# Transformer layer with differential causal attention and a Hadamard-folded gated feed-forward block

A Trainium2 kernel in Tile, and a series of changes to it. Each change is traced through the code, then its result is given.

The kernel runs 96 attention units, 24 for each of four head groups, through one software pipeline: step k computes scores and exponentials of unit k, and later steps combine the two maps, transpose them through DRAM, multiply by the values, project the result and add it into `acc`. TensorE writes PSUM through three two-bank `sc` slots and two one-bank `o` slots, VectorE and ScalarE empty them, and GpSimd takes the inverse square roots and issues several loads. The lists `before`, `mid`, `between` and `after` weave the projections, the folding of the feed-forward weights and the generator `ffn_pieces` into those steps. The semaphore waits for a tile's data and slot follow from the order in which the code writes and reads each tile, so the place of a call in the step loop decides what it reads and which slot it waits for.

## The inputs

The reference program's inputs, by name, type and shape:

~~~text
L0_attn_hidden_states: float32 [1, 2048, 256]
L0_attn_Wqkv_w: float32 [4096, 256]
L0_attn_Wqkv_b: float32 [4096]
L0_attn_lambda_q1: float32 [128]
L0_attn_lambda_k1: float32 [128]
L0_attn_lambda_q2: float32 [128]
L0_attn_lambda_k2: float32 [128]
L0_attn_subln_w: float32 [256]
L0_attn_out_w: float32 [256, 2048]
L0_attn_out_b: float32 [256]
L0_ffn_SU_ug: float32 [256]
L0_ffn_SU_dp: float32 [1024]
L0_ffn_Wscale_ug: float32 [2048]
L0_ffn_Wscale_dp: float32 [256]
L0_ffn_W_up: float32 [1024, 256]
L0_ffn_W_gate: float32 [1024, 256]
L0_ffn_W_down: float32 [256, 1024]
~~~

## The kernel

This version passes the check below.

~~~python
import math
from contextlib import ExitStack
import concourse.bass as bass
import concourse.tile as tile
from concourse import mybir
from concourse.bass import ts
from concourse.masks import make_causal_mask, make_identity
from concourse._compat import with_exitstack
F32 = mybir.dt.float32
AF = mybir.ActivationFunctionType
ALU = mybir.AluOpType
AX = mybir.AxisListType
PSUM = bass.MemoryType.PSUM
P = 128
S = 2048
HID = 256
H = 16
KV = 8
D = 128
NPAIR = H // 2
NG = KV // 2
INTER = 1024
NT = S // P
NB = S // 512
NFC = INTER // P
NS = S // 256
EPS = 1e-5
LAMBDA_INIT = 0.8 - 0.6 * math.exp(-0.3 * 1)
SCALE = D ** (-0.5)
LAG = 3
MASKED = -1e30
LOWEST = -3e38
C_QKB = 0
C_SUBLN = 24
C_SUUG = 26
C_SUDP = 28
C_WSUG = 36
NCOL = 52
@with_exitstack
def kernel_body(
    ctx: ExitStack,
    tc: tile.TileContext,
    x: bass.AP,
    wqkvT: bass.AP,
    vbias: bass.AP,
    lams: bass.AP,
    outwT: bass.AP,
    outb: bass.AP,
    cols: bass.AP,
    wscale_dp: bass.AP,
    wupT: bass.AP,
    wgateT: bass.AP,
    wdownT: bass.AP,
    had: bass.AP,
    out: bass.AP,
):
    nc = tc.nc
    const = ctx.enter_context(tc.tile_pool(name="const", bufs=1))
    ident = const.tile([P, P], F32, name="ident")
    make_identity(nc, ident)
    hadm = const.tile([P, P], F32, name="hadm")
    make_causal_mask(nc, hadm, MASKED)
    mask = const.tile([P, 64], F32, name="mask")
    for p in range(2):
        nc.gpsimd.tensor_copy(mask[ts(p, 64), :], hadm[ts(p, 64), ts(p, 64)])
    mhalf = const.tile([P, 4], F32, name="mhalf")
    nc.gpsimd.memset(mhalf, -0.5)
    colv = const.tile([P, NCOL], F32, name="colv")
    outb_bc = const.tile([P, HID], F32, name="outb_bc")
    nlam = const.tile([P, 1], F32, name="nlam")
    acc = const.tile([P, NT, HID], F32, name="acc")
    def rstd_of(pool, src, n, tag):
        st = pool.tile([P, 4, 6], F32, tag="st" + tag, name="st" + tag)
        mv = pool.tile([P, 4, 2], F32, tag="mv" + tag, name="mv" + tag)
        for t in range(n):
            nc.vector.bn_stats(st[:, t, :], src[t] if isinstance(src, list) else src[:, t, :])
            nc.vector.bn_aggr(mv[:, t, :], st[:, t, :])
        ve = pool.tile([P, 4], F32, tag="ve" + tag, name="ve" + tag)
        nc.vector.tensor_scalar(ve[:, :n], mv[:, :n, 1], EPS, None, ALU.add)
        rstd = pool.tile([P, 4], F32, tag="rs" + tag, name="rs" + tag)
        nc.gpsimd.tensor_tensor(rstd[:, :n], ve[:, :n], mhalf[:, :n], ALU.pow)
        return mv, rstd
    def normalise(dst, src, mv, rstd, t):
        nc.vector.tensor_scalar(
            dst, src, mv[:, t, 0:1], rstd[:, t : t + 1], ALU.subtract, ALU.mult
        )
    x4 = x.rearrange("(b t p) d -> b p t d", p=P, t=4)
    x2 = x.rearrange("(b t s q) d -> b s q t d", t=2, s=2, q=64)
    outv = out.rearrange("(b t s q) d -> b s q t d", t=2, s=2, q=64)
    with ExitStack() as actx:
        ep = actx.enter_context(tc.tile_pool(name="ep", bufs=3))
        op = actx.enter_context(tc.tile_pool(name="op", bufs=2))
        sm = actx.enter_context(tc.tile_pool(name="sm", bufs=4))
        wop = actx.enter_context(tc.tile_pool(name="wop", bufs=1))
        qkp = actx.enter_context(tc.tile_pool(name="qkp", bufs=1))
        dram = actx.enter_context(tc.tile_pool(name="dram", bufs=4, space=bass.MemoryType.DRAM))
        ps_s = actx.enter_context(tc.tile_pool(name="ps_s", bufs=3, space=PSUM))
        ps_o = actx.enter_context(tc.tile_pool(name="ps_o", bufs=2, space=PSUM))
        actx.enter_context(tc.manual_schedule())
        qT = [qkp.tile([P, NT, 2, 2, 64], F32, name=f"q{m}") for m in range(2)]
        kT = [qkp.tile([P, S], F32, name=f"k{m}") for m in range(2)]
        vt = qkp.tile([P, NT, HID], F32, name="v")
        xstack = ExitStack()
        xtp = xstack.enter_context(tc.tile_pool(name="xtp", bufs=1, side="right"))
        xnT = xtp.tile([P, 2, S], F32, name="xnT")
        wsrc = wqkvT.rearrange("(c p) o -> p c o", p=P)
        loaded = {}
        def load_qkv(g, engine, pieces=1):
            wq = xtp.tile([P, 2, 1024], F32, tag="wq", name=f"wq_{g}")
            vb = xtp.tile([P, 256], F32, tag="vb", name=f"vb_{g}")
            step = 512 // pieces
            for lo in range(0, 512, step):
                engine.dma_start(
                    wq[:, :, lo : lo + step], wsrc[:, :, g * 512 + lo : g * 512 + lo + step]
                )
            for lo, at in ((512, 2048 + g * 256), (768, 3072 + g * 256)):
                engine.dma_start(wq[:, :, lo : lo + 256], wsrc[:, :, at : at + 256])
            nc.gpsimd.dma_start(vb, vbias[:, ts(g, 256)].to_broadcast([P, 256]))
            loaded[g] = wq, vb
        wos = {}
        def load_wo(g):
            wo = wop.tile([P, 2, 2, HID], F32, tag="wo", name=f"wo_{g}")
            nc.gpsimd.dma_start(
                wo.rearrange("p h c o -> p (h c) o"),
                outwT[ts(g, 512), :].rearrange("(k p) o -> p k o", p=P),
            )
            wos[g] = wo
        def scale_wo(g):
            for c in range(2):
                nc.vector.tensor_scalar(
                    wos[g][:, :, c, :],
                    wos[g][:, :, c, :],
                    colv[:, C_SUBLN + c : C_SUBLN + c + 1],
                    1.0 - LAMBDA_INIT,
                    ALU.mult,
                    ALU.mult,
                )
        def project_heads(g, nb, j2, both=True):
            wq, _ = loaded[g]
            cols4 = ts(nb, 512)
            pp = ps_s.tile([P, 1024], F32, tag="sc", name=f"pp_{g}_{nb}_{j2}")
            for h in range(2):
                j = 2 * j2 + h
                for c in range(2):
                    nc.tensor.matmul(
                        pp[:, ts(h, 512)],
                        lhsT=wq[:, c, ts(j, P)],
                        rhs=xnT[:, c, cols4],
                        start=(c == 0),
                        stop=(c == 1),
                    )
            for h in range(2):
                j = 2 * j2 + h
                col = g * 4 + j if j < 4 else H + g * 2 + j - 4
                bias = colv[:, C_QKB + col : C_QKB + col + 1]
                src = pp[:, ts(h, 512)]
                if j < 4:
                    dst = qT[h][:, ts(nb, 4), :, j2, :].rearrange("d t s q -> d (t s) q")
                    src = src.rearrange("d (t q) -> d t q", q=64)
                else:
                    dst = kT[h][:, cols4]
                if h == 0 or not both:
                    nc.scalar.activation(dst, src, AF.Identity, bias=bias)
                else:
                    nc.vector.tensor_scalar(dst, src, bias, None, ALU.add)
        def project_values(g, nb):
            wq, vb = loaded[g]
            pp = ps_s.tile([P, 1024], F32, tag="sc", name=f"pv_{g}_{nb}")
            for t in range(4):
                for c in range(2):
                    nc.tensor.matmul(
                        pp[:, ts(t, 256)],
                        lhsT=xnT[:, c, ts(nb * 4 + t, P)],
                        rhs=wq[:, c, 768:1024],
                        start=(c == 0),
                        stop=(c == 1),
                    )
            nc.vector.tensor_tensor(
                vt[:, ts(nb, 4), :],
                pp.rearrange("p (t e) -> p t e", e=256),
                vb.unsqueeze(1).to_broadcast([P, 4, 256]),
                ALU.add,
            )
        class Unit:
            def __init__(self, g, i, subs):
                self.g, self.i, self.subs = g, i, subs
                self.ns = len(subs)
                self.nk = i + 1
                self.L = [i * P + 64 * (s + 1) for s in subs]
                self.at = [a * self.nk * P for a in range(self.ns)]
                self.ng = self.nk if self.ns == 2 else (self.nk + 1) // 2
                self.n = f"{g}_{i}_{subs[0]}"
            def half(self, h):
                return [(h, 0), (h, 1)] if self.ns == 2 else [(0, h)]
            def part(self, m, a):
                return self.es[m][:, self.at[a] : self.at[a] + self.L[a]]
        def cuts(L):
            if L % 512 == 64 and L > 64:
                first = 320 if L == 576 else 704
                return [first, L - first]
            return [min(1024, L - c) for c in range(0, L, 1024)]
        def begin(u):
            u.es = [ep.tile([P, S], F32, tag=f"e{m}", name=f"e{m}_{u.n}", bufs=2 + m) for m in range(2)]
            u.mx = sm.tile([P, 4, 2], F32, tag="mx", name=f"mx_{u.n}")
            u.last = sm.tile([P, 4], F32, tag="last", name=f"last_{u.n}")
            u.nb = sm.tile([P, 4], F32, tag="nb", name=f"nb_{u.n}")
            u.d = sm.tile([P, 2, 2], F32, tag="d", name=f"d_{u.n}")
        def scores(u, half):
            for a, m in u.half(half):
                k0 = 2 * a + m
                L = u.L[a]
                e = u.part(m, a)
                best = LOWEST
                at = 0
                for c, w in enumerate(cuts(L)):
                    sc = ps_s.tile([P, 1024], F32, tag="sc", name=f"sc_{u.n}_{k0}_{c}")
                    for lo in range(0, w, 512):
                        ww = min(512, w - lo)
                        nc.tensor.matmul(
                            sc[:, lo : lo + ww],
                            lhsT=qT[m][:, u.i, u.subs[a]].rearrange("d p q -> d (p q)"),
                            rhs=kT[m][:, at + lo : at + lo + ww],
                            start=True,
                            stop=True,
                        )
                    ends = at + w == L
                    full = w - 64 if ends else w
                    if full:
                        nc.vector.tensor_scalar(
                            e[:, at : at + full],
                            sc[:, :full],
                            1.0,
                            best,
                            ALU.mult,
                            ALU.max,
                            accum_out=u.mx[:, k0, c : c + 1],
                        )
                        best = u.mx[:, k0, c : c + 1]
                    if ends:
                        nc.vector.tensor_tensor_reduce(
                            e[:, L - 64 : L],
                            sc[:, full : full + 64],
                            mask,
                            1.0,
                            best,
                            ALU.add,
                            ALU.max,
                            accum_out=u.last[:, k0 : k0 + 1],
                        )
                    at += w
            lo, hi = (2 * half, 2 * half + 2) if u.ns == 2 else (half, half + 1)
            nc.vector.tensor_scalar(u.nb[:, lo:hi], u.last[:, lo:hi], -SCALE, None, ALU.mult)
        def exponentials(u, half):
            for a, m in u.half(half):
                e = u.part(m, a)
                nc.scalar.activation(
                    e,
                    e,
                    AF.Exp,
                    bias=u.nb[:, 2 * a + m : 2 * a + m + 1],
                    scale=SCALE,
                    accum_out=u.d[:, a, m : m + 1],
                )
        def pad(u):
            lo, hi = u.L[0], (u.at[1] if u.ns == 2 else 256 * u.ng)
            if hi > lo:
                nc.gpsimd.memset(u.es[0][:, lo:hi], 0.0)
        def combine(u, moved):
            d1, d2 = u.d[:, : u.ns, 0], u.d[:, : u.ns, 1]
            r2 = sm.tile([P, 2], F32, tag="r2", name=f"r2_{u.n}")
            nc.vector.reciprocal(r2[:, : u.ns], d2)
            cf = sm.tile([P, 2], F32, tag="cf", name=f"cf_{u.n}")
            nc.vector.scalar_tensor_tensor(
                cf[:, : u.ns], d1, nlam, r2[:, : u.ns], ALU.mult, ALU.mult
            )
            u.ed = sm.tile([P, 2], F32, tag="ed", name=f"ed_{u.n}", bufs=8)
            for a in range(u.ns):
                e0, e1 = u.part(0, a), u.part(1, a)
                nc.vector.scalar_tensor_tensor(
                    e0, e1, cf[:, a : a + 1], e0, ALU.mult, ALU.add
                )
            turn(u)
            if moved:
                arrive_out(moved)
            arrive(u)
            nc.vector.scalar_tensor_tensor(
                u.ed[:, : u.ns], d1, EPS, d1, ALU.mult, ALU.mult
            )
        def turn(u):
            e, x = u.es
            ng = u.ng
            xv = x[:, : 256 * ng].rearrange("p (g a c r) -> p r g a c", a=4, g=ng, r=2)
            order = "p (r g a c) -> p r g a c" if u.ns == 2 else "p (g r a c) -> p r g a c"
            ev = e[:, : 256 * ng].rearrange(order, g=ng, r=2, a=4)
            for r in range(2):
                nc.vector.transpose(xv[:, r], ev[:, r])
            dr = dram.tile([NT // 2, 4, 32, 4, 64], F32, tag="dr", name=f"dr_{u.n}")
            nc.sync.dma_start(
                dr[:ng].rearrange("g b q a w -> (b q) g (a w)"),
                x[:, : 256 * ng].rearrange("p (g w) -> p g w", g=ng),
            )
            u.dr = dr
        def arrive(u):
            ng, dr = u.ng, u.dr
            u.pt = ep.tile([P, S], F32, tag="pt", name=f"pt_{u.n}")
            for a in range(4):
                nc.sync.dma_start(
                    u.pt[ts(a, 32), : 256 * ng].rearrange("p (k w) -> p k w", w=64),
                    dr[:ng, :, :, a, :].rearrange("g b q w -> q (g b) w"),
                )
        def values(u):
            u.po = ps_o.tile([P, 512], F32, tag="o", name=f"po_{u.n}")
            ptv = u.pt[:, : 256 * u.ng].rearrange("p (g q r) -> p g r q", q=P, r=2)
            for a in range(u.ns):
                for kc in range(u.nk):
                    g, r = (kc, a) if u.ns == 2 else (kc // 2, kc % 2)
                    nc.tensor.matmul(
                        u.po[:, ts(a, HID)],
                        lhsT=ptv[:, g, r, :],
                        rhs=vt[:, kc, :],
                        start=(kc == 0),
                        stop=(kc == u.i),
                    )
            if (u.g, u.i) not in outs:
                outs[u.g, u.i] = op.tile([P, 2, HID], F32, tag="osb", name=f"osb_{u.g}_{u.i}")
            u.osb = outs[u.g, u.i][:, u.subs[0] : u.subs[0] + u.ns, :]
            nc.scalar.copy(u.osb.rearrange("p s e -> p (s e)"), u.po[:, : u.ns * HID])
            u.ss = sm.tile([P, 2], F32, tag="ss", name=f"ss_{u.n}")
            for a in range(u.ns):
                nc.scalar.activation(
                    u.po[:, ts(a, HID)],
                    u.po[:, ts(a, HID)],
                    AF.Square,
                    accum_out=u.ss[:, a : a + 1],
                )
        def inverse(u):
            w = sm.tile([P, 2], F32, tag="u", name=f"u_{u.n}")
            nc.vector.scalar_tensor_tensor(
                w[:, : u.ns], u.ss[:, : u.ns], 1.0 / 256.0, u.ed[:, : u.ns], ALU.mult, ALU.add
            )
            f = sm.tile([P, 2], F32, tag="f", name=f"f_{u.n}")
            nc.gpsimd.tensor_tensor(f[:, : u.ns], w[:, : u.ns], mhalf[:, : u.ns], ALU.pow)
            for a in range(u.ns):
                nc.gpsimd.tensor_scalar(
                    u.osb[:, a, :], u.osb[:, a, :], f[:, a : a + 1], None, ALU.mult
                )
        outs = {}
        def complete(u):
            return u and u.subs[-1] == 1
        def turn_out(u):
            osb = outs[u.g, u.i]
            xo = op.tile([P, 512], F32, tag="xo", name=f"xo_{u.n}", bufs=1)
            xv = xo.rearrange("p (g a c r) -> p r g a c", a=4, g=2, r=2)
            ev = osb.rearrange("p r (g a c) -> p r g a c", g=2, a=4)
            for r in range(2):
                nc.vector.transpose(xv[:, r], ev[:, r])
            dr = dram.tile([2, 4, 32, 4, 64], F32, tag="do", name=f"do_{u.n}")
            nc.sync.dma_start(
                dr.rearrange("g b q a w -> (b q) g (a w)"),
                xo.rearrange("p (g w) -> p g w", g=2),
            )
            u.do = dr
        def arrive_out(u):
            dr = u.do
            u.oT = op.tile([P, 2, 2, P], F32, tag="oT", name=f"oT_{u.n}")
            for a in range(4):
                nc.sync.dma_start(
                    u.oT[ts(a, 32)].rearrange("e c p (b w) -> e (c p b) w", w=64),
                    dr[:, :, :, a, :].rearrange("g b q w -> q (g b) w"),
                )
        def project_out(u):
            u.pout = ps_o.tile([P, 512], F32, tag="o", name=f"pout_{u.n}")
            for p in range(2):
                for c in range(2):
                    nc.tensor.matmul(
                        u.pout[:, :HID],
                        lhsT=u.oT[:, c, p, :],
                        rhs=wos[u.g][:, p, c, :],
                        start=(p == 0 and c == 0),
                        stop=(p == 1 and c == 1),
                    )
        def accumulate(u):
            before = acc[:, u.i, :] if u.g else outb_bc
            nc.vector.tensor_add(acc[:, u.i, :], u.pout[:, :HID], before)
        pstack = ExitStack()
        xin = pstack.enter_context(tc.tile_pool(name="xin", bufs=3, side="right"))
        xsm = pstack.enter_context(tc.tile_pool(name="xsm", bufs=2, side="right"))
        xts = []
        for b in range(NB):
            xt = xin.tile([P, 4, HID], F32, tag="xt", name=f"xt_{b}")
            nc.sync.dma_start(xt, x4[b])
            xts.append(xt)
        nc.gpsimd.dma_start(colv, cols)
        load_qkv(0, nc.scalar, pieces=2)
        def norm_in(b):
            xt = xts[b]
            mv, rstd = rstd_of(xsm, xt, 4, "x")
            for t in range(4):
                normalise(xt[:, t, :], xt[:, t, :], mv, rstd, t)
        def turn_in(b):
            xt = xts[b]
            pst = ps_s.tile([P, 1024], F32, tag="sc", name=f"pst_{b}").rearrange(
                "p (c q) -> p c q", c=2
            )
            for t in range(4):
                for c in range(2):
                    nc.tensor.transpose(pst[:, c, ts(t, P)], xt[:, t, ts(c, P)], ident)
            nc.scalar.copy(xnT[:, 0, ts(b, 512)], pst[:, 0])
            nc.vector.tensor_copy(xnT[:, 1, ts(b, 512)], pst[:, 1])
        lt = xsm.tile([P, 4, D], F32, tag="lt", name="lt", bufs=1)
        def load_lambdas():
            nc.gpsimd.dma_start(
                lt.rearrange("p k d -> p (k d)"), lams.to_broadcast([P, 4 * D])
            )
            load_wo(0)
            nc.gpsimd.dma_start(outb_bc, outb.to_broadcast([P, HID]))
            nc.gpsimd.dma_start(hadm, had)
        def lambdas():
            ls = xsm.tile([P, 2], F32, tag="ls", name="ls", bufs=1)
            for k in range(2):
                nc.vector.tensor_mul(lt[:, 2 * k, :], lt[:, 2 * k, :], lt[:, 2 * k + 1, :])
            nc.vector.tensor_reduce(
                ls, lt.rearrange("p (k two) d -> p k two d", two=2)[:, :, 0, :], AX.X, ALU.add
            )
            le = xsm.tile([P, 2], F32, tag="le", name="le", bufs=1)
            nc.scalar.activation(le, ls, AF.Exp)
            nc.vector.scalar_tensor_tensor(
                nlam, le[:, 1:2], LAMBDA_INIT, le[:, 0:1], ALU.subtract, ALU.subtract
            )
            scale_wo(0)
        ffn = {}
        def load_ffn():
            xstack.close()
            ffw = actx.enter_context(tc.tile_pool(name="ffw", bufs=1, side="right"))
            ffn["up"] = ffw.tile([P, 2, INTER], F32, name="wup")
            ffn["gate"] = ffw.tile([P, 2, INTER], F32, name="wgate")
            ffn["down"] = ffw.tile([P, NFC, HID], F32, name="wdown")
            nc.gpsimd.dma_start(ffn["up"], wupT.rearrange("(c p) f -> p c f", p=P))
            nc.gpsimd.dma_start(ffn["gate"], wgateT.rearrange("(c p) f -> p c f", p=P))
            nc.gpsimd.dma_start(ffn["down"], wdownT.rearrange("(c p) o -> p c o", p=P))
            ffn["tmp_stack"] = ExitStack()
            ffn["tmp"] = ffn["tmp_stack"].enter_context(
                tc.tile_pool(name="fold", bufs=1, side="right")
            )
            ffn["wsd"] = ffn["tmp"].tile([P, HID], F32, name="wsd")
            nc.gpsimd.dma_start(ffn["wsd"], wscale_dp.to_broadcast([P, HID]))
        def mix_in(which):
            w = ffn[which]
            sd = ffn["tmp"].tile([P, 2, INTER], F32, tag="t0", name=f"sd_{which}")
            nc.vector.tensor_add(sd[:, 0, :], w[:, 0, :], w[:, 1, :])
            nc.vector.tensor_sub(sd[:, 1, :], w[:, 0, :], w[:, 1, :])
            ffn["mixed"] = sd
        def fold_in(which):
            w, sd = ffn[which], ffn["mixed"]
            for c in range(2):
                pf = ps_s.tile([P, 1024], F32, tag="sc", name=f"pf_{which}_{c}")
                for k in range(2):
                    nc.tensor.matmul(
                        pf[:, ts(k, 512)],
                        lhsT=hadm,
                        rhs=sd[:, c, ts(k, 512)],
                        start=True,
                        stop=True,
                    )
                nc.vector.tensor_scalar(
                    w[:, c, :],
                    pf,
                    colv[:, C_SUUG + c : C_SUUG + c + 1],
                    1.0 / 16.0,
                    ALU.mult,
                    ALU.mult,
                )
        def mix_down(n):
            h = 1 << n
            src = ffn["mixed"] if n else ffn["down"]
            bt = ffn["tmp"].tile([P, NFC, HID], F32, tag=f"t{n % 2}", name=f"bt{n}")
            sv = src.rearrange("p (g two h) o -> p g two (h o)", two=2, h=h)
            dv = bt.rearrange("p (g two h) o -> p g two (h o)", two=2, h=h)
            nc.vector.tensor_add(dv[:, :, 0, :], sv[:, :, 0, :], sv[:, :, 1, :])
            nc.vector.tensor_sub(dv[:, :, 1, :], sv[:, :, 0, :], sv[:, :, 1, :])
            ffn["mixed"] = bt
            if n == 2:
                nc.vector.tensor_scalar(ffn["wsd"], ffn["wsd"], 1.0 / 32.0, None, ALU.mult)
        def fold_down(q):
            src = ffn["mixed"]
            pf = ps_s.tile([P, 1024], F32, tag="sc", name=f"pfd_{q}")
            for k in range(2):
                nc.tensor.matmul(
                    pf[:, ts(k, 512)],
                    lhsT=hadm,
                    rhs=src[:, 4 * q + 2 * k : 4 * q + 2 * k + 2, :],
                    start=True,
                    stop=True,
                )
            for k in range(4):
                j = 4 * q + k
                nc.vector.scalar_tensor_tensor(
                    ffn["down"][:, j, :],
                    pf[:, ts(k, HID)],
                    colv[:, C_SUDP + j : C_SUDP + j + 1],
                    ffn["wsd"],
                    ALU.mult,
                    ALU.mult,
                )
        def open_ffn():
            ffn["tmp_stack"].close()
            ffn["p"] = actx.enter_context(tc.tile_pool(name="fp", bufs=3, side="right"))
        def load_x(b):
            ffn["xr", b] = ffn["p"].tile([P, 2, HID], F32, tag="xr", name=f"xr_{b}", bufs=2)
            for s in range(2):
                nc.gpsimd.dma_start(ffn["xr", b][s::2], x2[b, s])
        def front1(b):
            ffn["ln", b] = rstd_of(ffn["p"], acc[:, ts(b, 2), :], 2, "a")
        def front2(b):
            y = acc[:, ts(b, 2), :]
            for t in range(2):
                normalise(y[:, t, :], y[:, t, :], *ffn["ln", b], t)
            nc.vector.tensor_add(y, ffn["xr", b], y)
            ffn["ln", b] = rstd_of(ffn["p"], y, 2, "b")
        def front3(b):
            for t in range(2):
                normalise(ffn["xr", b][:, t, :], acc[:, 2 * b + t, :], *ffn["ln", b], t)
        def turn_ffn(b):
            xr = ffn["xr", b]
            tx = ps_s.tile([P, 1024], F32, tag="sc", name=f"tx_{b}")[:, :512]
            for c in range(2):
                for t in range(2):
                    nc.tensor.transpose(tx[:, ts(2 * c + t, P)], xr[:, t, ts(c, P)], ident)
            xnT = ffn["p"].tile([P, 2, 256], F32, tag="fxnT", name=f"fxnT_{b}", bufs=2)
            nc.scalar.copy(xnT.rearrange("p c q -> p (c q)"), tx)
            ffn["xnT", b] = xnT
        def hidden(b, k):
            ps = ps_s.tile([P, 1024], F32, tag="sc", name=f"gu_{b}_{k}")
            xnT = ffn["xnT", b]
            for j in range(2):
                fc = 2 * k + j
                for n, which in enumerate(("gate", "up")):
                    for c in range(2):
                        nc.tensor.matmul(
                            ps[:, ts(2 * j + n, 256)],
                            lhsT=ffn[which][:, c, ts(fc, P)],
                            rhs=xnT[:, c, :],
                            start=(c == 0),
                            stop=(c == 1),
                        )
            for j in range(2):
                fc = 2 * k + j
                pg, pu = ps[:, ts(2 * j, 256)], ps[:, ts(2 * j + 1, 256)]
                wsu = colv[:, C_WSUG + fc : C_WSUG + fc + 1]
                wsg = colv[:, C_WSUG + NFC + fc : C_WSUG + NFC + fc + 1]
                hT = ffn["p"].tile([P, 256], F32, tag="hT", name=f"hT_{b}_{fc}", bufs=10)
                nc.scalar.activation(hT, pg, AF.Sigmoid, scale=wsg)
                nc.vector.scalar_tensor_tensor(hT, pg, wsg, hT, ALU.mult, ALU.mult)
                nc.vector.scalar_tensor_tensor(hT, pu, wsu, hT, ALU.mult, ALU.mult)
                ffn["hT", b, fc] = hT
        def back(b):
            if b:
                pd = ps_s.tile([P, 2, 512], F32, tag="sc", name=f"pd_{b}")
                pd = [pd[:, t, :HID] for t in range(2)]
            else:
                pd = [
                    ps_s.tile([P, 1024], F32, tag="sc", name=f"pd_{b}_{t}")[:, :HID]
                    for t in range(2)
                ]
            for t in range(2):
                for fc in range(NFC):
                    nc.tensor.matmul(
                        pd[t],
                        lhsT=ffn["hT", b, fc][:, ts(t, P)],
                        rhs=ffn["down"][:, fc, :],
                        start=(fc == 0),
                        stop=(fc == NFC - 1),
                    )
            ffn["pd", b] = pd
        def finish1(b, lo=0, n=2):
            ffn["ln", b, lo] = rstd_of(ffn["p"], ffn["pd", b][lo : lo + n], n, "c")
        def finish2(b, lo=0, n=2):
            tag, bufs = ("xr", 2) if lo else ("y", 1)
            z = ffn["p"].tile([P, 2, HID], F32, tag=tag, name=f"y_{b}_{lo}", bufs=bufs)[:, :n, :]
            for t in range(n):
                normalise(z[:, t, :], ffn["pd", b][lo + t], *ffn["ln", b, lo], t)
            nc.vector.tensor_add(z, z, acc[:, 2 * b + lo : 2 * b + lo + n, :])
            for s, engine in enumerate((nc.sync, nc.sync if b else nc.scalar)):
                engine.dma_start(outv[b, s][:, lo : lo + n, :], z[s::2])
        def ffn_pieces():
            for b in range(NS - 1, -1, -1):
                prev, nxt = b + 1 < NS, b > 0
                if nxt:
                    load_x(b - 1)
                yield hidden(b, 0)
                if nxt:
                    front2(b - 1)
                if prev:
                    yield back(b + 1)
                    finish1(b + 1)
                    finish2(b + 1)
                yield hidden(b, 1)
                if nxt:
                    front3(b - 1)
                yield hidden(b, 2)
                if nxt:
                    turn_ffn(b - 1)
                    if b > 1:
                        front1(b - 2)
                yield hidden(b, 3)
            back(0)
            for lo in range(2):
                finish1(0, lo, 1)
                finish2(0, lo, 1)
        pieces = ffn_pieces()
        def ffn_piece():
            next(pieces, None)
        units = []
        for g in range(NG):
            short = [Unit(g, i, (0, 1)) for i in range(NT // 2)]
            rows = range(NT // 2, NT) if g == 0 else range(NT - 1, NT // 2 - 1, -1)
            long = [Unit(g, i, (h,)) for i in rows for h in range(2)]
            units += short + long if g == 0 else long + short[::-1]
        place = {(u.g, u.i, u.subs[0]): k for k, u in enumerate(units)}
        before, mid, between, after = {}, {}, {}, {}
        def put(where, step, f, *args, **kw):
            where.setdefault(step, []).append(lambda: f(*args, **kw))
        def put_block(where, steps, g, nb, parts, both=True):
            for step, part in zip(steps, parts):
                if part == 3:
                    put(where, step, project_values, g, nb)
                else:
                    put(where, step, project_heads, g, nb, part, both=both)
        put(before, 0, norm_in, 0)
        put(before, 0, load_lambdas)
        put(before, 0, turn_in, 0)
        put_block(before, [0] * 2, 0, 0, [2, 0], both=False)
        put(before, 0, norm_in, 1)
        put(before, 0, turn_in, 1)
        put_block(before, [0] * 2, 0, 0, [1, 3], both=False)
        put(before, 0, norm_in, 2)
        put_block(mid, [0] * 2, 0, 1, [0, 1], both=False)
        put(between, 0, turn_in, 2)
        put_block(between, [0] * 2, 0, 1, [2, 3], both=False)
        put(between, 0, lambdas)
        put(mid, 1, norm_in, 3)
        put_block(mid, [1] * 2, 0, 2, [0, 1], both=False)
        put_block(between, [1, 1], 0, 2, [2, 3], both=False)
        put(mid, 2, turn_in, 3)
        put_block(between, [2, 3, 3, 4], 0, 3, range(4), both=False)
        put(after, 4, pstack.close)
        for g in range(1, NG):
            end = place[g, NT - 1, 0]
            put(after, end - 12, load_qkv, g, nc.sync)
            put(after, end + LAG + 2, load_wo, g)
            put(mid, end + LAG + 3, scale_wo, g)
            if g == 1:
                for nb in range(3):
                    put_block(between, [end + 5 - 2 * nb, end + 6 - 2 * nb], g, nb, [0, 1])
                put_block(before, [end] * 2, g, 3, [0, 1])
                for nb in range(4):
                    put_block(before, [end], g, nb, [2])
                    put_block(after, [end + 2], g, nb, [3])
            else:
                put_block(between, [end - 5, end - 4, end - 4, end - 3], g, 3, range(4))
                put_block(between, [end - 3, end - 3, end - 2, end - 2], g, 2, range(4))
                put_block(between, [end - 2, end - 1, end - 1], g, 1, range(3))
                put_block(after, [end - 1, end], g, 1, [3])
                put_block(before, [end], g, 0, [2])
                put_block(between, [end, end + 1], g, 0, [0, 1])
                put_block(after, [end + 2], g, 0, [3])
        last = len(units)
        first = place[NG - 1, NT - 1, 0]
        put(after, first + 3, load_ffn)
        put(after, first + 5, mix_in, "up")
        put(after, first + 6, fold_in, "up")
        put(after, first + 6, mix_in, "gate")
        put(after, first + 7, fold_in, "gate")
        for n in range(3):
            put(after, first + 8 + n, mix_down, n)
        put(after, first + 11, fold_down, 0)
        put(after, first + 12, fold_down, 1)
        put(after, first + 12, open_ffn)
        put(after, first + 12, load_x, NS - 1)
        for j, part in enumerate((front1, front2, front3)):
            put(after, first + 14 + j, part, NS - 1)
        put(after, first + 16, front1, NS - 2)
        put(before, last - 5, turn_ffn, NS - 1)
        for where, step, count in (
            *((between, last - 4 + j, 1) for j in range(4)),
            *((w, last + j, 1) for j in range(LAG + 3) for w in (before, between)),
            (after, last + LAG + 3, 6 * NS),
        ):
            for _ in range(count):
                put(where, step, ffn_piece)
        at = lambda k: units[k] if 0 <= k < len(units) else None
        for step in range(len(units) + LAG + 4):
            for f in before.get(step, ()):
                f()
            new, mixed = at(step), at(step - 1)
            ripe, out1, out2, out3, out4 = (at(step - LAG - k) for k in range(5))
            if new:
                begin(new)
                scores(new, 0)
            if new:
                exponentials(new, 0)
            if out1:
                inverse(out1)
            if complete(out4):
                accumulate(out4)
            if complete(out2):
                turn_out(out2)
            if mixed:
                combine(mixed, out2 if complete(out2) else None)
            elif complete(out2):
                arrive_out(out2)
            for f in mid.get(step, ()):
                f()
            for f in between.get(step, ()):
                f()
            if new:
                pad(new)
                scores(new, 1)
            if ripe:
                values(ripe)
            if complete(out3):
                project_out(out3)
            if new:
                exponentials(new, 1)
            for f in after.get(step, ()):
                f()
def _hadamard(n):
    import numpy as np
    h = np.ones((1, 1), np.float32)
    while len(h) < n:
        h = np.block([[h, h], [h, -h]])
    return np.ascontiguousarray(h, dtype=np.float32)
def kernel(**inputs):
    import numpy as np
    import concourse.bacc as bacc
    from concourse.bass_utils import run_bass_kernel_spmd
    a = {k: np.asarray(v) for k, v in inputs.items()}
    at, ff = "L0_attn_", "L0_ffn_"
    def columns(v):
        return v.reshape(-1, P).T
    def row(*vs):
        return np.ascontiguousarray(np.concatenate([v.reshape(1, -1) for v in vs], axis=1))
    xin = a[at + "hidden_states"]
    qkvb = a[at + "Wqkv_b"]
    nqk = (H + KV) * D
    arrays = {
        "x": xin.reshape(S, HID),
        "wqkvT": a[at + "Wqkv_w"].T,
        "vbias": row(qkvb[nqk:]),
        "lams": row(*(a[at + "lambda_" + n] for n in ("q1", "k1", "q2", "k2"))),
        "outwT": a[at + "out_w"].T,
        "outb": row(a[at + "out_b"]),
        "cols": np.concatenate(
            [
                columns(v)
                for v in (
                    qkvb[:nqk],
                    a[at + "subln_w"],
                    a[ff + "SU_ug"],
                    a[ff + "SU_dp"],
                    a[ff + "Wscale_ug"],
                )
            ],
            axis=1,
        ),
        "wscale_dp": row(a[ff + "Wscale_dp"]),
        "wupT": a[ff + "W_up"].T,
        "wgateT": a[ff + "W_gate"].T,
        "wdownT": a[ff + "W_down"].T,
        "had": _hadamard(P),
    }
    nc = bacc.Bacc("TRN2", target_bir_lowering=False, num_devices=1)
    feeds, args = {}, []
    for name, v in arrays.items():
        v = np.ascontiguousarray(v)
        feeds[f"in_{name}"] = v
        args.append(
            nc.dram_tensor(f"in_{name}", v.shape, mybir.dt.from_np(v.dtype), kind="ExternalInput").ap()
        )
    args.append(nc.dram_tensor("out_0", (S, HID), F32, kind="ExternalOutput").ap())
    with tile.TileContext(nc) as tc:
        kernel_body(tc, *args)
    r = run_bass_kernel_spmd(nc, [feeds], core_ids=[0])
    return r.results[0]["out_0"].reshape(xin.shape)
~~~

## The check

Each version is built for the chip and then run in the instruction-level simulator with its race detector on. The run must end, and the outputs must be finite and agree with the reference within bounds. A version can fail by a data race (a PSUM bank conflict among them), a semaphore race, a deadlock, NaN or inf, wrong values, a read of memory that it has not written, or a refusal by the build. The simulator fills memory that was never written with NaN and refuses most reads of bytes that still belong to an earlier tile. Tile gives a tile its slot at its first write; tiles of one tag take their slots in the order in which the code first writes them, while other ready work may be reordered; a deadlock over slots is found when the kernel is built.

## Change 1, to the kernel above

~~~diff
--- before.py
+++ after.py
@@ -73,7 +73,7 @@
         st = pool.tile([P, 4, 6], F32, tag="st" + tag, name="st" + tag)
         mv = pool.tile([P, 4, 2], F32, tag="mv" + tag, name="mv" + tag)
         for t in range(n):
-            nc.vector.bn_stats(st[:, t, :], src[t] if isinstance(src, list) else src[:, t, :])
+            nc.vector.bn_stats(st[:, t, :], src[:, t, :])
             nc.vector.bn_aggr(mv[:, t, :], st[:, t, :])
         ve = pool.tile([P, 4], F32, tag="ve" + tag, name="ve" + tag)
         nc.vector.tensor_scalar(ve[:, :n], mv[:, :n, 1], EPS, None, ALU.add)
@@ -554,18 +554,11 @@
                 nc.vector.scalar_tensor_tensor(hT, pu, wsu, hT, ALU.mult, ALU.mult)
                 ffn["hT", b, fc] = hT
         def back(b):
-            if b:
-                pd = ps_s.tile([P, 2, 512], F32, tag="sc", name=f"pd_{b}")
-                pd = [pd[:, t, :HID] for t in range(2)]
-            else:
-                pd = [
-                    ps_s.tile([P, 1024], F32, tag="sc", name=f"pd_{b}_{t}")[:, :HID]
-                    for t in range(2)
-                ]
+            pd = ps_s.tile([P, 2, 512], F32, tag="sc", name=f"pd_{b}")[:, :, :HID]
             for t in range(2):
                 for fc in range(NFC):
                     nc.tensor.matmul(
-                        pd[t],
+                        pd[:, t, :],
                         lhsT=ffn["hT", b, fc][:, ts(t, P)],
                         rhs=ffn["down"][:, fc, :],
                         start=(fc == 0),
@@ -573,15 +566,15 @@
                     )
             ffn["pd", b] = pd
         def finish1(b, lo=0, n=2):
-            ffn["ln", b, lo] = rstd_of(ffn["p"], ffn["pd", b][lo : lo + n], n, "c")
+            ffn["ln", b, lo] = rstd_of(ffn["p"], ffn["pd", b][:, lo : lo + n, :], n, "c")
         def finish2(b, lo=0, n=2):
             tag, bufs = ("xr", 2) if lo else ("y", 1)
             z = ffn["p"].tile([P, 2, HID], F32, tag=tag, name=f"y_{b}_{lo}", bufs=bufs)[:, :n, :]
             for t in range(n):
-                normalise(z[:, t, :], ffn["pd", b][lo + t], *ffn["ln", b, lo], t)
+                normalise(z[:, t, :], ffn["pd", b][:, lo + t, :], *ffn["ln", b, lo], t)
             nc.vector.tensor_add(z, z, acc[:, 2 * b + lo : 2 * b + lo + n, :])
-            for s, engine in enumerate((nc.sync, nc.sync if b else nc.scalar)):
-                engine.dma_start(outv[b, s][:, lo : lo + n, :], z[s::2])
+            for s in range(2):
+                nc.sync.dma_start(outv[b, s][:, lo : lo + n, :], z[s::2])
         def ffn_pieces():
             for b in range(NS - 1, -1, -1):
                 prev, nxt = b + 1 < NS, b > 0
@@ -682,8 +675,8 @@
         put(after, first + 16, front1, NS - 2)
         put(before, last - 5, turn_ffn, NS - 1)
         for where, step, count in (
-            *((between, last - 4 + j, 1) for j in range(4)),
-            *((w, last + j, 1) for j in range(LAG + 3) for w in (before, between)),
+            *((w, last - 4 + j, 1) for j in range(4) for w in (between, after)),
+            *((w, last + j, 1) for j in range(LAG + 1) for w in (before, between)),
             (after, last + LAG + 3, 6 * NS),
         ):
             for _ in range(count):
@@ -697,7 +690,6 @@
             if new:
                 begin(new)
                 scores(new, 0)
-            if new:
                 exponentials(new, 0)
             if out1:
                 inverse(out1)
@@ -711,15 +703,15 @@
                 arrive_out(out2)
             for f in mid.get(step, ()):
                 f()
-            for f in between.get(step, ()):
-                f()
             if new:
                 pad(new)
                 scores(new, 1)
+            for f in between.get(step, ()):
+                f()
+            if complete(out3):
+                project_out(out3)
             if ripe:
                 values(ripe)
-            if complete(out3):
-                project_out(out3)
             if new:
                 exponentials(new, 1)
             for f in after.get(step, ()):
~~~

The change indexes `pd` as one three-dimensional view, issues some `ffn_piece` calls earlier, and moves the `between` calls after `scores(new, 1)` and `project_out` before `values`. Two things are to be checked: whether every `front1` comes after the last group's `accumulate` of the `acc` rows it reads, and whether `finish1` and `finish2` select row tiles of `pd` by its middle dimension.

In the last group, `accumulate` handles row i ≤ 7 in step 102 − i and row i ≥ 8 in step 80 + 2(15 − i). Calls 1 to 8 of `ffn_piece` now fall in steps 92 to 95, calls 9 to 16 in steps 96 to 99, and the rest in `after` of step 102. `front1(5)`, `front1(4)` and `front1(3)` sit in calls 4, 9 and 14, in steps 93, 96 and 98; their rows are complete in steps 90, 94 and 96. Calls 19, 24 and 29 run in step 102 behind its `accumulate`. Every `front1` reads finished rows.

`pd` has shape [128, 2, 256]. `finish1` slices `[:, lo : lo + n, :]` and `rstd_of` takes `src[:, t, :]`; `finish2` takes `[:, lo + t, :]`. With `lo=1, n=1` both reach row tile 1.

Of the moved calls, `project_out` and `values` each take an `o` slot whose old tile was already read, by `accumulate` or by ScalarE, ahead of it in code order. No `between` projection writes a block that its own step's unit reads: step 47 writes block 1 while unit 47 reads block 0.

Verdict: it passes the check.

Result: the version passed the check.

## Change 2, on top of change 1

~~~diff
--- before.py
+++ after.py
@@ -675,8 +675,8 @@
         put(after, first + 16, front1, NS - 2)
         put(before, last - 5, turn_ffn, NS - 1)
         for where, step, count in (
-            *((w, last - 4 + j, 1) for j in range(4) for w in (between, after)),
-            *((w, last + j, 1) for j in range(LAG + 1) for w in (before, between)),
+            *((between, last - 4 + j, 1) for j in range(4)),
+            *((w, last + j, 1) for j in range(LAG + 3) for w in (before, between)),
             (after, last + LAG + 3, 6 * NS),
         ):
             for _ in range(count):
~~~

The change places one `ffn_piece` instead of two in each of the last four unit steps and two more steps of pieces after them. Two things are to be checked: whether every `front1` and `front2` in `ffn_pieces` follows the `accumulate` calls for its `acc` rows, and whether the scheduled calls exhaust `ffn_pieces` within the step loop.

Calls 1 to 4 of `ffn_piece` now fall in `between` of steps 92 to 95. Calls 5 to 16 follow in pairs, `before` and `between`, in steps 96 to 101, and 48 more wait in `after` of step 102. `front1(5)`, `front1(4)` and `front1(3)` belong to calls 4, 9 and 14, thus to steps 95, 98 and 100. The last group's `accumulate` completes their rows in steps 90, 94 and 96. `front1(2)`, `front1(1)` and `front1(0)` are in calls 19, 24 and 29, all in step 102, where row 0 is accumulated ahead of the `after` loop. For b ≤ 5, `front2(b)` comes two calls behind `front1(b)`; `front2(6)` is call 2, in step 93, with rows 12 and 13 done by step 86. No row is read early.

`ffn_pieces` yields 4 times for b = 7 and 5 times for each of the other seven values, 39 in all. The fortieth call runs `back(0)` and both halves of `finish1` and `finish2`. The schedule places 4 + 12 + 48 = 64 calls, the surplus ones return `None`, and `range(len(units) + LAG + 4)` includes step 102. The generator therefore ends inside the loop.

Verdict: it passes the check.

Result: the version passed the check.

## Change 3, to the kernel above

~~~diff
--- before.py
+++ after.py
@@ -507,8 +507,7 @@
             ffn["p"] = actx.enter_context(tc.tile_pool(name="fp", bufs=3, side="right"))
         def load_x(b):
             ffn["xr", b] = ffn["p"].tile([P, 2, HID], F32, tag="xr", name=f"xr_{b}", bufs=2)
-            for s in range(2):
-                nc.gpsimd.dma_start(ffn["xr", b][s::2], x2[b, s])
+            nc.gpsimd.dma_start(ffn["xr", b], x2[b])
         def front1(b):
             ffn["ln", b] = rstd_of(ffn["p"], acc[:, ts(b, 2), :], 2, "a")
         def front2(b):
@@ -548,20 +547,13 @@
                 pg, pu = ps[:, ts(2 * j, 256)], ps[:, ts(2 * j + 1, 256)]
                 wsu = colv[:, C_WSUG + fc : C_WSUG + fc + 1]
                 wsg = colv[:, C_WSUG + NFC + fc : C_WSUG + NFC + fc + 1]
-                hT = ffn["p"].tile([P, 256], F32, tag="hT", name=f"hT_{b}_{fc}", bufs=10)
+                hT = ffn["p"].tile([P, 256], F32, tag="hT", name=f"hT_{b}_{fc}", bufs=11)
                 nc.scalar.activation(hT, pg, AF.Sigmoid, scale=wsg)
                 nc.vector.scalar_tensor_tensor(hT, pg, wsg, hT, ALU.mult, ALU.mult)
                 nc.vector.scalar_tensor_tensor(hT, pu, wsu, hT, ALU.mult, ALU.mult)
                 ffn["hT", b, fc] = hT
         def back(b):
-            if b:
-                pd = ps_s.tile([P, 2, 512], F32, tag="sc", name=f"pd_{b}")
-                pd = [pd[:, t, :HID] for t in range(2)]
-            else:
-                pd = [
-                    ps_s.tile([P, 1024], F32, tag="sc", name=f"pd_{b}_{t}")[:, :HID]
-                    for t in range(2)
-                ]
+            pd = ps_s.tile([P, 2, 512], F32, tag="sc", name=f"pd_{b}")[:, :, :HID]
             for t in range(2):
                 for fc in range(NFC):
                     nc.tensor.matmul(
~~~

The change loads `xr` with one DMA, gives `hT` eleven buffers, and makes `pd` one PSUM tile view for every `b`. Two things are to be checked: whether the DMA in `load_x` places each row of `x2[b]` in the `xr` partition where `acc` holds that row, and whether `back`, `finish1` and `finish2` index the same dimension of `pd` for row tiles.

`finish2` adds `acc` to `z` and stores `z[s::2]` to `outv[b, s]`, so partition 2q + s of `acc` holds row 64s + q of its tile. `x2[b]` runs in the order s, q, t, d. Taken in element order by one DMA, row 64s + q goes to partition 64s + q: partition 1 receives row 1, where `acc` holds row 64. `front2` would add the wrong residual, a fault that would show in the output values of a run.

`back` now has one view `pd` of shape [128, 2, 256] for every `b`, but its matmul still writes `pd[t]`. The Trainium skill's page "SBUF — State Buffer" says that an engine takes an operand's partitions from dim 0 alone. The integer index removes that dimension and leaves [2, 256], an output of 2 partitions. The weights `ffn["hT", b, fc][:, ts(t, P)]` have 128 columns and need 128 output partitions.

`finish1` and `finish2` also index dimension 0, but the sixth piece reaches `back(7)` before the seventh reaches them. The build stops at that matmul, ahead of any run that the misplaced load could spoil.

Verdict: the build refuses it.

Result: the version was refused by the build.

~~~text
AssertionError: matmul output partition dimension mismatch: expected 128 (lhsT free dimension), but got 2
  line 614, in <lambda>: where.setdefault(step, []).append(lambda: f(*args, **kw))
  line 604, in ffn_piece: next(pieces, None)
  line 586, in ffn_pieces: yield back(b + 1)
  line 559, in back: nc.tensor.matmul(
~~~

## Change 4, on top of change 1

~~~diff
--- before.py
+++ after.py
@@ -703,6 +703,8 @@
                 arrive_out(out2)
             for f in mid.get(step, ()):
                 f()
+            for f in between.get(step, ()):
+                f()
             if new:
                 pad(new)
                 scores(new, 1)
~~~

The change adds a loop over the `between` calls ahead of `pad` and `scores(new, 1)`, keeping the existing loop after them. Two things are to be checked: whether `lambdas` multiplies `lt` and scales `wos[0]` exactly once, and whether every `front1` reached through `ffn_piece` follows the `accumulate` calls that complete its `acc` rows.

`put(between, 0, lambdas)` stores one call, and both loops of step 0 now run it. The first run turns `lt[:, 0, :]` into q1·k1 in place; the second multiplies by k1 again, and likewise for the other pair. `nlam` is then rewritten from these sums, and `combine` first reads it in step 1, so every unit subtracts with a wrong factor. `scale_wo(0)` also runs twice, which leaves an extra `colv` factor times `1.0 - LAMBDA_INIT` in `wos[0]`.

The `ffn_piece` calls in `between` are doubled too, so steps 92 to 99 hold three calls each. Call 19, with `front1(2)`, falls in `before` of step 98. Row 4 belongs to unit 91, whose `accumulate(out4)` comes later in that same step. Call 24, with `front1(1)`, falls in step 99, while row 2 is accumulated in step 100. Both take mean and deviation from rows that lack the last group's share, and `front2` later normalises the completed rows with them.

The repeated `project_heads` calls only rewrite equal values. The attention factor, group 0's weights and these statistics are wrong in the output.

Verdict: it gives wrong values.

Result: the version gave wrong values.

~~~text
output 0 (1, 2048, 256): relative error 1.406e-01 (under 2e-2 is asked for); farthest at (0, 592, 168): 2.190528154373169 for 0.7910164594650269
~~~

## Change 5, on top of change 1

~~~diff
--- before.py
+++ after.py
@@ -640,8 +640,8 @@
         for g in range(1, NG):
             end = place[g, NT - 1, 0]
             put(after, end - 12, load_qkv, g, nc.sync)
-            put(after, end + LAG + 2, load_wo, g)
-            put(mid, end + LAG + 3, scale_wo, g)
+            put(after, end + LAG, load_wo, g)
+            put(mid, end + LAG + 1, scale_wo, g)
             if g == 1:
                 for nb in range(3):
                     put_block(between, [end + 5 - 2 * nb, end + 6 - 2 * nb], g, nb, [0, 1])
@@ -677,24 +677,24 @@
         for where, step, count in (
             *((w, last - 4 + j, 1) for j in range(4) for w in (between, after)),
             *((w, last + j, 1) for j in range(LAG + 1) for w in (before, between)),
-            (after, last + LAG + 3, 6 * NS),
+            (after, last + LAG + 2, 6 * NS),
         ):
             for _ in range(count):
                 put(where, step, ffn_piece)
         at = lambda k: units[k] if 0 <= k < len(units) else None
-        for step in range(len(units) + LAG + 4):
+        for step in range(len(units) + LAG + 3):
             for f in before.get(step, ()):
                 f()
             new, mixed = at(step), at(step - 1)
-            ripe, out1, out2, out3, out4 = (at(step - LAG - k) for k in range(5))
+            ripe, out1, out2, out3 = (at(step - LAG - k) for k in range(4))
             if new:
                 begin(new)
                 scores(new, 0)
                 exponentials(new, 0)
             if out1:
                 inverse(out1)
-            if complete(out4):
-                accumulate(out4)
+            if complete(out3):
+                accumulate(out3)
             if complete(out2):
                 turn_out(out2)
             if mixed:
@@ -708,10 +708,10 @@
                 scores(new, 1)
             for f in between.get(step, ()):
                 f()
-            if complete(out3):
-                project_out(out3)
             if ripe:
                 values(ripe)
+            if complete(out2):
+                project_out(out2)
             if new:
                 exponentials(new, 1)
             for f in after.get(step, ()):
~~~

The change runs `project_out` and `accumulate` one step earlier, after `values`, moves `load_wo` and `scale_wo` two steps earlier, and shortens the step loop by one. Two things are to be checked: whether the single `wo` slot holds one group's weights through its last `project_out` without a circular wait, and whether each `project_out` reads an `oT` that `arrive_out` has filled.

`wop` has one slot. With `end` = 24g, the old group's last `project_out` now runs in step `end + 4`, after `load_wo` in `after` of `end + 3` and `scale_wo` in `mid` of `end + 4`. The load waits for that read, and `scale_wo` holds VectorE until the load lands. TensorE must therefore reach `project_out` without VectorE work that comes behind `scale_wo`. Unit `end + 4` has L = 1728, so `scores(new, 1)` needs two `sc` tiles, and group 1 adds one for `project_heads`. The three slots were last used by tiles that are emptied ahead of `scale_wo` in code order, so all three fit. The old tiles in the `o` slots that `values` and `project_out` take are likewise read ahead of it, by ScalarE or by `accumulate`. `inverse` of unit `end - 1` precedes the load on GpSimd. No circle closes.

Inside one step `turn_out(out2)` comes first, then `arrive_out(out2)`, through `combine` or the `elif`, and only then `project_out(out2)`. The matmuls read `oT` after its four DMAs in code order, and the dependency carries a semaphore.

`accumulate(out3)` follows one step later. Row 0 is complete in step 101, ahead of the final pieces in `after` of that step, which is the loop's last.

Verdict: it passes the check.

Result: the version passed the check.
